# A change to a kernel

A Trainium2 kernel in raw Bass. Each change is traced through the code before it is run; then its result is given, and at the end why.

## The inputs

The reference program's inputs, by name, type and shape:

~~~text
x: float32 [4, 512, 256]
ctx_1024: float32 [4, 512, 256]
g_xattn: float32 [1]
g_ffn: float32 [1]
L0_xattn_Wq: float32 [256, 256]
L0_xattn_bq: float32 [256]
L0_xattn_Wk: float32 [256, 256]
L0_xattn_bk: float32 [256]
L0_xattn_Wv: float32 [256, 256]
L0_xattn_bv: float32 [256]
L0_xattn_Wf: float32 [16, 64]
L0_xattn_bf: float32 [64]
L0_xattn_Wo: float32 [256, 256]
L0_xattn_bo: float32 [256]
L0_ffn_index_b: int32 [512]
L0_ffn_index_t: int32 [512]
L0_ffn_sw1: float32 [128, 256]
L0_ffn_sb1: float32 [128]
L0_ffn_sw2: float32 [128, 256]
L0_ffn_sb2: float32 [128]
L0_ffn_sw3: float32 [256, 128]
L0_ffn_sb3: float32 [256]
L0_ffn_s_ln_g: float32 [128]
L0_ffn_s_ln_b: float32 [128]
L0_ffn_sg_w: float32 [1, 256]
L0_ffn_sg_b: float32 [1]
L0_ffn_eg_w: float32 [8, 256]
L0_ffn_eg_b: float32 [8]
L0_ffn_exp_bias: float32 [8]
L0_ffn_ew1: float32 [8, 128, 256]
L0_ffn_eb1: float32 [8, 128]
L0_ffn_ew2: float32 [8, 128, 256]
L0_ffn_eb2: float32 [8, 128]
L0_ffn_ew3: float32 [8, 256, 128]
L0_ffn_eb3: float32 [8, 256]
L0_ffn_sel_ln_g: float32 [128]
L0_ffn_sel_ln_b: float32 [128]
~~~

## The kernel

This version passes the check below. Parts that the changes do not touch are left out, as marked.

~~~python
from contextlib import ExitStack
import concourse.bass as bass
from concourse import mybir
P = 128
F32 = mybir.dt.float32
F32R = mybir.dt.float32r
BF16 = mybir.dt.bfloat16
I32 = mybir.dt.int32
U32 = mybir.dt.uint32
ALU = mybir.AluOpType
ACT = mybir.ActivationFunctionType
AX_X = mybir.AxisListType.X
LN_EPS = 1e-5
ATT_EPS = 1e-8
def flamingo_block(nc, x, ctx_t, w_q, w_k, w_v, w_o, w_f_diag, rows_a, rows_b, cols, sw12, sw3, w_gate, ew, eb, index,
                   ident, part_mask, out):
    NB, S, D = 4, 512, x.shape[1]
    N = NB * S
    T = S // P
    KD = D // P
    HD, FD = 16, w_f_diag.shape[1] // 8
    PAIRS = D // (2 * HD)
    PG = PAIRS // KD
    H = sw3.shape[0]
    E = w_gate.shape[1] - 1
    EP = E // 2
    MT = index.shape[2]
    M = MT * P
    EC = ew.shape[1]
    ECB = EC // NB
    assert 2 * FD == P and H == P and PG == 4 and T == 4 and MT == 4 and KD == 2 and ECB * NB == EC
    R_BV, R_BF, R_BO, R_GX = 0, D, D + FD, 2 * D + FD
    R_SB, R_GB, R_XB = 0, 2 * H + D, 2 * H + D + E + 1
    C_BQ, C_BK, C_BF, C_SG, C_SB, C_EG, C_EB = 0, 2, 4, 5, 6, 7, 8
    scratch_x1 = nc.dram_tensor("scratch_x1", (N, D), F32).ap()
    scratch_sh = nc.dram_tensor("scratch_sh", (N, D), F32).ap()
    def by_tile(a):
        return a.rearrange("(g p) d -> p g d", p=P)
    def by_k(a):
        return a.rearrange("(k p) n -> p k n", p=P)
    with ExitStack() as ctx:
        def sb(name, shape, dt=F32):
            return ctx.enter_context(nc.sbuf_tensor(name, shape, dt))
        def sb_split(name, shape):
            return sb(name + "_hi", shape, F32R), sb(name + "_lo", shape, F32R)
        def sem(name):
            return ctx.enter_context(nc.semaphore(name))
        wq2, wk2, wv2, wo2 = (sb_split(n, [P, KD, D]) for n in ("wq", "wk", "wv", "wo"))
        wf2 = sb_split("wf", [P, 8 * FD])
        sw12_2 = sb_split("sw12s", [P, KD, 2 * H])
# ... lines 51 to 69 left out
        xs = sb("xs", [P, NB * T, D])
        x1 = xs
        ctx_sb = sb("ctx_sb", [P, KD, S])
        ctx2 = sb_split("ctx", [P, KD, S])
        kT2 = sb_split("kT", [P, KD, S])
        vv = sb("vv", [P, T, D])
        x_cur = sb("x_cur", [P, T, D])
# ... lines 77 to 79 left out
        xnT2 = sb_split("xnT", [P, KD, S])
# ... lines 81 to 105 left out
        nm3 = sb("nm3", [P, T])
        rs3 = sb("rs3", [P, T])
        xg, shg = (qf[:, 2 * n:2 * n + 2, :].rearrange("p a n -> p (a n)").rearrange("p (t d) -> p t d", t=MT)
                   for n in range(2))
        ebs = qf[:, 4:8, :]
        xgn, base, fin = xs[:, 0:4, :], xs[:, 4:8, :], xs[:, 8:12, :]
        acc_h, acc_y = xs[:, 12:16, :], ctx_sb[:].rearrange("p k (n d) -> p (k n) d", d=D)
        part_h = (x_cur[:], at[:].rearrange("p k (n d) -> p (k n) d", d=D))
        part_y = (xn[:], ew_st[:, 0:2, :].rearrange("p k (n d) -> p (k n) d", d=D))
        xgT2 = kT2
        sgm, hum, hzm, znm = (vv[:, n, :].rearrange("p (i h) -> p i h", i=2) for n in range(4))
        zfm = kf_sum[:, S:S + 2 * P].rearrange("p (i q) -> p i q", i=2)
        zTm2 = tuple(a[:, 1, :].rearrange("p (i q) -> p i q", q=P) for a in aT2)
        idx_i = sb("idx_i", [P, 2, MT], I32)
        idf = sb("idf", [P, 8, MT])
        gidx = sb("gidx", [P, MT], U32)
        sidx = sb("sidx", [P, MT], U32)
        stg = sb("stg", [P, MT, 6])
        mvg = sb("mvg", [P, MT, 2])
# ... lines 125 to 146 left out
        bank = [ctx.enter_context(nc.psum_tensor(f"bank{i}", [P, 512], F32)) for i in range(8)]
        down_bank = [bank[n] for n in (5, 6, 7, 5, 6, 7, 5, 6, 0, 1, 2, 3, 5, 6, 7, 0)]
        down_before = [max((v for v in range(u) if down_bank[v] is down_bank[u]), default=None) for u in range(16)]
        def halves(b):
            return b[:].rearrange("p (t d) -> p t d", t=2)
        def quarters(b):
            return b[:].rearrange("p (t d) -> p t d", t=4)
# ... lines 154 to 161 left out
        x_cur_in, cur_ready, held, pool_held, act_held = (
            sem(n) for n in ("x_cur_in", "cur_ready", "held", "pool_held", "act_held"))
        (w_hi, w_lo, ctx0_hi, ctx_hi, ctx_ready, ew_hi, ew_lo, kT_hi, kT_ready, xnT_hi, xnT_ready, qT_hi, qT_ready,
         aT_hi, aT_ready) = (
            sem(n) for n in ("w_hi", "w_lo", "ctx0_hi", "ctx_hi", "ctx_ready", "ew_hi", "ew_lo", "kT_hi", "kT_ready",
                             "xnT_hi", "xnT_ready", "qT_hi", "qT_ready", "aT_hi", "aT_ready"))
        pe_k, pe_v, pe_xt, pe_q, pe_kf, pe_qf, pe_kv, pe_kvt, pe_den, pe_num, pe_wo = (
            sem(n) for n in ("pe_k", "pe_v", "pe_xt", "pe_q", "pe_kf", "pe_qf", "pe_kv", "pe_kvt", "pe_den", "pe_num", "pe_wo"))
        (xn_ready, xb_ready, v_ready, kf_added, kf_ready, kfs_part, kfs_ready, qf_ready, kvs_ready, kvd_zero, kvd_ready,
         den_ready, rden_ready, at_ready, x1_ready) = (
            sem(n) for n in ("xn_ready", "xb_ready", "v_ready", "kf_added", "kf_ready", "kfs_part", "kfs_ready",
                             "qf_ready", "kvs_ready", "kvd_zero", "kvd_ready", "den_ready", "rden_ready", "at_ready",
                             "x1_ready"))
        st2_ready, mv2_ready = (sem(n) for n in ("st2_ready", "mv2_ready"))
        pe_h, pe_zt, pe_y = (sem(n) for n in ("pe_h", "pe_zt", "pe_y"))
        (sg_ready, hu_ready, hz_ready, st3_ready, mv3_ready, ve3_ready, rs3_ready,
         zn_ready, z_hi, zT_ready, sh_ready, yo_ready) = (
            sem(n) for n in ("sg_ready", "hu_ready", "hz_ready", "st3_ready",
                             "mv3_ready", "ve3_ready", "rs3_ready", "zn_ready", "z_hi", "zT_ready", "sh_ready",
                             "yo_ready"))
        idx_step, idx_ready, dve_g, rsg_ready, xgn_ready, pe_xgt, xgT_hi, xgT_ready, pe_gate, gate_added, sc_ready = (
            sem(n) for n in ("idx_step", "idx_ready", "dve_g", "rsg_ready", "xgn_ready", "pe_xgt", "xgT_hi", "xgT_ready",
                             "pe_gate", "gate_added", "sc_ready"))
        rank_ready, route_step, dif_ready, swt_ready, oh_ready, oh3_ready, pe_oht, ohT_ready, pe_eb, ebs_ready = (
            sem(n) for n in ("rank_ready", "route_step", "dif_ready", "swt_ready", "oh_ready", "oh3_ready", "pe_oht",
                             "ohT_ready", "pe_eb", "ebs_ready"))
        cw_ready, base_step = sem("cw_ready"), sem("base_step")
        (h_pick, h_two, h_half, y_pick, y_two, y_half, f_step) = (
            sem(n) for n in ("h_pick", "h_two", "h_half", "y_pick", "y_two", "y_half", "f_step"))
        h_sum, y_sum = sem("h_sum"), sem("y_sum")
        (pe_hm, h_part, hs_ready, sgm_ready, dve_m, ve_m_ready, rsm_ready, znm_ready, pe_ztm, zm_hi, zTm_ready,
# ... lines 193 to 196 left out
        def row(a, n):
            return rows_sb[:, a:a + n]
        def row2(a, n):
            return rows2_sb[:, a:a + n]
        def col(a):
            return cols_sb[:, a:a + 1]
        def bc(a, n):
            return a.unsqueeze(1).to_broadcast([P, n, a.shape[1]])
        def bcl(a, n):
            return a.unsqueeze(2).to_broadcast([P, a.shape[1], n])
        def staged(n, like):
            a = stage[:, n, :]
            return a.rearrange("p (k n) -> p k n", k=like.shape[1]) if len(like.shape) == 3 else a[:, 0:like.shape[1]]
        SPLITS = [(staged(n, w[0]), w, s_, v) for n, (w, s_, v) in enumerate(
# ... lines 211 to 214 left out
        def _(sp):
# ... lines 216 to 218 left out
            for k in range(KD):
                sp.dma_start(ctx_sb[:, k, :], ctx_v[:, k, 0:S]).then_inc((in_ctx_a, in_ctx_b)[k], 16)
            sp.dma_start(xs[:, 0:T, :], xv[:, 0:T, :]).then_inc(in_x0, 16)
            for n in range(1, 4):
                src = (w_v, w_q, w_f_diag)[n - 1]
                sp.dma_start(SPLITS[n][0], src if n == 3 else by_k(src)).then_inc(SPLITS[n][2], 16)
            sp.dma_start(rows_sb[:], rows_a.partition_broadcast(P)).then_inc(in_rows, 16)
            sp.dma_start(rows2_sb[:], rows_b.partition_broadcast(P)).then_inc(in_moe, 16)
# ... lines 227 to 229 left out
            for n in range(3):
                sp.dma_start(eb_st[n * E:n * E + E, :], eb).then_inc(in_moe, 16)
            sp.dma_start(xs[:, T:NB * T, :], xv[:, T:NB * T, :]).then_inc(in_x, 16)
            sp.dma_start(ew_st[:], ew[:, 0:ECB, :]).then_inc(in_ew, 16)
            sp.dma_start(wg_sb[:], by_k(w_gate)).then_inc(in_wg, 16)
            s1, s2, o = by_tile(scratch_x1), by_tile(scratch_sh), by_tile(out)
            def load_cur(b):
                sp.dma_start(x_cur[:], xs[:, bass.ds(b * T, T), :]).then_inc(x_cur_in, 16)
            def load_batch(b):
                sp.wait_ge(ctx_ready, b + 1)
                sp.dma_start(ctx_sb[:], ctx_v[:, :, bass.ds(b * S, S)]).then_inc(in_ctx, 16)
                sp.wait_ge(ew_lo, ECB * b)
                sp.dma_start(ew_st[:], ew[:, bass.ds(b * ECB, ECB), :]).then_inc(in_ew, 16)
            def store_x1(b):
                sp.wait_ge(x1_ready, 2 * b + 2)
                sp.dma_start(s1[:, bass.ds(b * T, T), :], x1[:, bass.ds(b * T, T), :]).then_inc(x1_stored, 16)
            sp.wait_ge(in_x, 16)
            load_cur(1)
            with sp.Fori(1, NB - 1) as b:
                load_batch(b)
                sp.wait_ge(xn_ready, 4 * b + 4)
                load_cur(b + 1)
            load_batch(NB - 1)
            store_x1(0)
            with sp.Fori(0, NB - 1) as b:
                sp.wait_ge(xn_ready, 4 * b + 4 * NB)
                load_cur(b)
                store_x1(b + 1)
            sp.wait_ge(xn_ready, 8 * NB - 4)
            load_cur(NB - 1)
            with sp.Fori(0, NB) as b:
                sp.wait_ge(sh_ready, 2 * b + 4)
                sp.dma_start(s2[:, bass.ds(b * T, T), :], sh).then_inc(sh_stored, 16)
                sp.wait_ge(yo_ready, 2 * b + 4)
                sp.dma_start(o[:, bass.ds(b * T, T), :], yo).then_inc(out_stored, 16)
            sp.wait_ge(scattered, 16 * MT)
        @block.tensor
        def _(pe):
            def mm3(dst, lhs, rhs, start, stop):
                pe.matmul(dst, lhs[0], rhs[0], start=start, stop=False)
                pe.matmul(dst, lhs[1], rhs[0], start=False, stop=False)
                return pe.matmul(dst, lhs[0], rhs[1], start=False, stop=stop)
            def cut(pair, *at):
                return tuple(a[at] for a in pair)
            ALL = slice(None)
            def tok(t):
                return slice(t * P, (t + 1) * P)
            def transposes(src, dst, k, done):
                for t in range(T):
                    last = pe.transpose(dst[:, t * P:(t + 1) * P], src[:, t, k * P:(k + 1) * P], ident_sb[:])
                last.then_inc(done, 1)
            def rows_t(n, waits, into=(bank[0], bank[1])):
                pe.wait_ge(xn_ready, 4 * n + 4)
                for k in range(KD):
                    if waits:
                        pe.wait_ge(xnT_hi, 2 * n - 1 + k)
                    transposes(xn, into[k], k, pe_xt)
            def out_proj(b, dsts):
                pe.wait_ge(aT_ready, 2 * b + 2)
                for n, dst in enumerate(dsts):
                    for t in (2 * n, 2 * n + 1):
                        for k in range(KD):
                            last = mm3(halves(dst)[:, t % 2, :], cut(aT2, ALL, k, tok(t)), cut(wo2, ALL, k),
                                       k == 0, k == KD - 1)
                    last.then_inc(pe_wo, 1)
            def key_features(b, j):
                t, c = j // 2, j % 2
                mm3(bank[2 + j % 4][:], cut(kT2, ALL, c, tok(t)), cut(wf2, ALL), True, True).then_inc(pe_kf, 1)
            def query_features(b, p):
                if p < 4:
                    pe.wait_ge(kf_added, 8 * b + p + 5)
                else:
                    pe.wait_ge(qf_ready, 8 * b + p - 3)
                mm3(bank[2 + p % 4][:], cut(wf2, ALL, slice((p % PG) * P, (p % PG + 1) * P)), cut(qT2, ALL, p // PG),
                    True, True).then_inc(pe_qf, 1)
            def attention(b, first):
                if first:
# ... lines 307 to 318 left out
                for n in range(2):
                    if not first:
                        pe.wait_ge(xnT_hi, 2 * b + 1 + n)
                    for t in (2 * n, 2 * n + 1):
                        for k in range(KD):
# ... lines 324 to 333 left out
                if first:
                    pe.wait_ge(w_lo, W_Q)
                pe.wait_ge(xnT_ready, 2 * b + 2)
                for m in range(KD):
                    pe.wait_ge(kT_hi, 2 * b + 1 + m)
# ... lines 339 to 385 left out
                for n in (1, 0):
                    for c in range(KD):
                        if n:
                            pe.wait_ge(qf_ready, 8 * b + 6 + 2 * c)
                        for g in range(PG):
                            last = pe.matmul(bank[2 + 2 * c + n][32 * g:32 * g + 32, :], kvd[:, KD * n + c, g, :],
                                             qf[:, PG * c + g, :], start=True, stop=True)
                        last.then_inc(pe_den if n else pe_num, 1)
            attention(0, True)
            pe.wait_ge(w_lo, W_O)
            with pe.Fori(1, NB) as b:
                attention(b, False)
            def bias(dst, at_):
                pe.matmul(dst, ones3[:], bias3[:, at_:at_ + 256], start=True, stop=False)
            def ffn_up(b, n):
                for t in (2 * n, 2 * n + 1):
                    dst = halves(bank[6 + n])[:, t % 2, :]
                    bias(dst, R_SB)
                    for k in range(KD):
                        last = mm3(dst, cut(xnT2, ALL, k, tok(t)), cut(sw12_2, ALL, k), False, k == KD - 1)
                last.then_inc(pe_h, 1)
            def up_again(b):
                pe.wait_ge(xnT_ready, 2 * NB + 2 * b + 2)
                for n in range(2):
                    pe.wait_ge(hz_ready, 2 * b - 1 + n)
                    ffn_up(b, n)
            def z_t(b):
                pe.wait_ge(zn_ready, 4 * b + 4)
                for t in range(T):
                    last = pe.transpose(bank[4][:, t * P:(t + 1) * P], zn[:, t, :], ident_sb[:])
                last.then_inc(pe_zt, 1)
            def ffn_down(b):
                pe.wait_ge(zT_ready, b + 1)
                pe.wait_ge(x1_ready, 2 * NB)
                for n in range(2):
                    pe.wait_ge(sh_ready, 2 * b + 1 + n)
                    pe.wait_ge(yo_ready, 2 * b + 1 + n)
                    for t in (2 * n, 2 * n + 1):
                        dst = halves(bank[2 + n])[:, t % 2, :]
                        bias(dst, R_SB + 2 * H)
                        last = mm3(dst, cut(zT2, ALL, tok(t)), cut(sw3_2, ALL), False, True)
                    last.then_inc(pe_y, 1)
            pe.wait_ge(w_lo, W_SW3)
            pe.wait_ge(bf_consts, 3)
            pe.wait_ge(parts, 5)
            pe.wait_ge(xnT_ready, 2 * NB + 2)
            ffn_up(0, 0)
            ffn_up(0, 1)
            rows_t(NB + 1, True)
            out_proj(NB - 1, (bank[2], bank[3]))
            up_again(1)
            with pe.Fori(1, NB - 1) as b:
                rows_t(b + (NB + 1), True)
                z_t(b - 1)
                up_again(b + 1)
                ffn_down(b - 1)
            z_t(NB - 2)
            ffn_down(NB - 2)
            pe.wait_ge(xgn_ready, 1)
            for k in range(KD):
                transposes(xgn, bank[k], k, pe_xgt)
            z_t(NB - 1)
            pe.wait_ge(xgT_hi, KD)
            pe.wait_ge(in_wg, 16)
            pe.wait_ge(hz_ready, 2 * NB)
            for t in range(MT):
                for k in range(KD):
# ... lines 453 to 455 left out
            def expert_up(t, j):
                if t and j < 2:
                    pe.wait_ge(h_pick, 4 * (t - 1) + 2 * j + 2)
                elif t:
                    pe.wait_ge(h_part, 4 * (t - 1) + 2 * j - 2)
                for k in range(KD):
                    last = mm3(bank[j][:], cut(xgT2, ALL, k, tok(t)), cut(ew2, ALL, k * EP + j), k == 0, k == KD - 1)
                last.then_inc(pe_hm, 1)
            def expert_bias(t):
                if t:
                    pe.wait_ge(ebs_ready, t)
                pe.matmul(bank[7][:], ohT[:, t, :], eb3p[:], start=True, stop=True).then_inc(pe_eb, 1)
            def z_expert_t(t):
                pe.wait_ge(znm_ready, t + 1)
                if t:
                    pe.wait_ge(zm_hi, t)
                else:
                    pe.wait_ge(z_hi, NB)
                pe.transpose(bank[4][:, 0:P], znm[:, t % 2, :], ident_sb[:]).then_inc(pe_ztm, 1)
# ... lines 475 to 521 left out
        def _(act):
            act.sem_inc(sh_ready, 2)
            act.sem_inc(sh_stored, 16)
            def weight_hi(n):
                st, w, s_, v = SPLITS[n]
                act.wait_ge(s_, v)
                act.activation(w[0][:], st, ACT.Copy).then_inc(w_hi, 1)
            def split_evac(dst, m, src, hi_sem, b=None):
                kw = {} if b is None else {"bias": b}
                f = ACT.Copy if b is None else ACT.Identity
                act.activation(dst[0][:, m, :], src[:], f, **kw)
                act.activation(full[:, m, :], src[:], f, **kw).then_inc(hi_sem, 1)
            weight_hi(0)
            for k in range(KD):
                act.wait_ge((in_ctx_a, in_ctx_b)[k], 16)
                act.activation(ctx2[0][:, k, :], ctx_sb[:, k, :], ACT.Copy).then_inc(ctx0_hi, 1)
            for n in range(1, 4):
                weight_hi(n)
            def rows_evac(n, low_taken, total, src=(bank[0], bank[1])):
                for k in range(KD):
                    act.wait_ge(pe_xt, 2 * n + 1 + k)
                    act.wait_ge(low_taken, total + k)
                    split_evac(xnT2, k, src[k], xnT_hi)
            def keys_evac(b, first):
                for m in range(KD):
                    act.wait_ge(pe_k, 2 * b + 1 + m)
                    if not first:
                        act.wait_ge(xnT_ready, 2 * b + 1 + m)
                    split_evac(kT2, m, bank[6 + m], kT_hi, col(C_BK + m))
            def output_hi(b, v_total):
                act.wait_ge(pe_v, v_total)
                act.sem_inc(act_held, 1)
                for c in range(KD):
                    act.wait_ge(at_ready, 2 * b + 1 + c)
                    act.activation(aT2[0][:, c, :], at[:, c, :], ACT.Copy).then_inc(aT_hi, 1)
            def expert_hi(b):
                act.wait_ge(in_ew, 16 * b + 16)
                act.sem_inc(act_held, 1)
                for n in range(ECB):
                    act.activation(ew2[0][:, b * ECB + n, :], ew_st[:, n, :], ACT.Copy).then_inc(ew_hi, 1)
            def attention(b, first):
                if first:
                    act.wait_ge(in_rows, 16)
# ... lines 565 to 575 left out
                for m in range(KD):
                    act.wait_ge(pe_q, 2 * b + 1 + m)
                    if first:
                        act.wait_ge(xnT_ready, 1 + m)
                    else:
                        act.wait_ge(kT_ready, 2 * b + 1 + m)
# ... lines 582 to 586 left out
                for p in range(PAIRS):
                    if p == 2:
                        expert_hi(b)
                    if p == 6:
                        act.wait_ge(pe_kv, b + 1)
                        act.activation(kvs[:], quarters(bank[6]), ACT.Copy).then_inc(kvs_ready, 1)
                    act.wait_ge(pe_qf, 8 * b + p + 1)
                    if first and p == 0:
                        act.wait_ge(w_lo, W_SW3)
                    act.activation(qf[:, p, :], bank[2 + p % 4][:], ACT.Relu, bias=col(C_BF)).then_inc(qf_ready, 1)
                rows_evac(b + 1, qT_ready, 2 * b + 1)
                for c in range(KD):
                    act.wait_ge(pe_den, 2 * b + c + 1)
                    if first and c == 0:
                        act.wait_ge(bf_consts, 1)
                    act.activation(at[:, c, :], bank[3 + 2 * c][:], ACT.Identity, bias=att_eps[:]).then_inc(den_ready, 1)
            attention(0, True)
            with act.Fori(1, NB) as b:
                attention(b, False)
            def rows_hi(n):
                for k in range(KD):
                    act.wait_ge(pe_xt, 2 * n + 1 + k)
                    act.activation(xnT2[0][:, k, :], bank[k][:], ACT.Copy).then_inc(xnT_hi, 1)
            def gate_sigmoid(b, n, first=False):
                act.wait_ge(pe_h, 2 * b + 1 + n)
                if not first:
                    act.wait_ge(hz_ready, 2 * b)
                act.activation(sg[:, 2 * n:2 * n + 2, :], halves(bank[6 + n])[:, :, 0:H], ACT.Sigmoid).then_inc(sg_ready, 1)
            def z_evac(b):
                act.wait_ge(pe_zt, b + 1)
                act.activation(z_full, bank[4][:], ACT.Identity, bias=col(C_SB), scale=col(C_SG))
                act.activation(zT2[0], bank[4][:], ACT.Identity, bias=col(C_SB), scale=col(C_SG)).then_inc(z_hi, 1)
            def shared_evac(b):
                for n in range(2):
                    act.wait_ge(pe_y, 2 * b + 1 + n)
                    act.wait_ge(sh_stored, 16 * b + 16)
                    act.activation(sh[:, 2 * n:2 * n + 2, :], halves(bank[2 + n]), ACT.Copy).then_inc(sh_ready, 1)
            output_hi(NB - 1, 2 * NB)
            gate_sigmoid(0, 0, True)
            gate_sigmoid(0, 1, True)
            rows_evac(NB + 1, xnT_ready, 2 * NB + 1)
            gate_sigmoid(1, 0)
            gate_sigmoid(1, 1)
            with act.Fori(1, NB - 1) as b:
                rows_hi(b + (NB + 1))
                z_evac(b - 1)
                gate_sigmoid(b + 1, 0)
                gate_sigmoid(b + 1, 1)
                shared_evac(b - 1)
            z_evac(NB - 2)
            for k in range(KD):
                act.wait_ge(pe_xgt, k + 1)
                act.activation(full[:, k, :], bank[k][:], ACT.Copy)
                act.activation(xgT2[0][:, k, :], bank[k][:], ACT.Copy).then_inc(xgT_hi, 1)
            shared_evac(NB - 2)
            z_evac(NB - 1)
            act.wait_ge(gate_added, 1)
            act.activation(sc[:], lg[:], ACT.Sigmoid).then_inc(sc_ready, 1)
            act.wait_ge(pe_oht, 1)
            act.activation(ohT[:], bank[7][:].bitcast(BF16)[0:3 * E, 0:MT * P].rearrange("p (t q) -> p t q", t=MT),
                           ACT.Copy).then_inc(ohT_ready, 1)
            act.wait_ge(dif_ready, 1)
            act.activation(swt[:, 0, :], dif[:], ACT.Sigmoid).then_inc(swt_ready, 1)
            act.activation(swt[:, 1, :], dif[:], ACT.Sigmoid, scale=-1.0).then_inc(swt_ready, 1)
            shared_evac(NB - 1)
            def pick(t, banks, made, dst, free, done):
                if t >= 2:
                    act.wait_ge(free, t - 1)
                for j in range(2):
                    act.wait_ge(made, EP * t + j + 1)
                    for par in range(2):
                        act.activation(dst[t % 2][:, 2 * j + par, :], halves(banks(j))[:, par, :], ACT.Copy,
                                       scale=oh[:, t, 2 * j + par:2 * j + par + 1]).then_inc(done, 1)
            def pick_hidden(t):
                pick(t, lambda j: bank[j], pe_hm, part_h, hs_ready, h_pick)
            def pick_down(t):
                pick(t, lambda j: down_bank[EP * t + j], pe_ym, part_y, fin_ready, y_pick)
            def expert_bias(t):
                act.wait_ge(pe_eb, t + 1)
                act.activation(ebs[:, t, :], bank[7][:], ACT.Copy).then_inc(ebs_ready, 1)
            def expert_gate(t):
                act.wait_ge(hs_ready, t + 1)
                act.activation(sgm[:, t % 2, :], acc_h[:, 2 * (t % 2), 0:H], ACT.Sigmoid).then_inc(sgm_ready, 1)
            def expert_z(t):
                act.wait_ge(pe_ztm, t + 1)
                if t >= 2:
                    act.wait_ge(zTm_ready, t - 1)
                    act.wait_ge(pe_ym, EP * (t - 1))
                act.activation(zfm[:, t % 2, :], bank[4][:, 0:P], ACT.Identity, bias=col(C_EB), scale=col(C_EG))
                act.activation(zTm2[0][:, t % 2, :], bank[4][:, 0:P], ACT.Identity, bias=col(C_EB), scale=col(C_EG))\
                   .then_inc(zm_hi, 1)
# ... lines 678 to 693 left out
        def _(dve):
            def low(dst, whole, hi, done):
                return dve.tensor_tensor(dst, whole, hi.bitcast(F32), ALU.subtract).then_inc(done, 1)
            def stats(src, st, mv, n, st_sem, mv_sem, total, by_register):
                for t in range(n):
                    last = dve.bn_stats(st[:, t, :], src(t))
                last.then_inc(st_sem, 1)
                aggregate(st, mv, n, st_sem, mv_sem, total, total, by_register)
            def aggregate(st, mv, n, st_sem, mv_sem, st_total, mv_total, by_register):
                dve.wait_ge(st_sem, st_total)
                if by_register:
                    dve.sem_inc(held, 1)
                for t in range(n):
                    last = dve.bn_aggr(mv[:, t, :], st[:, t, :])
                last.then_inc(mv_sem, 1)
                dve.wait_ge(mv_sem, mv_total)
            def weight_lo(n):
                st, w, s_, v = SPLITS[n]
                dve.wait_ge(w_hi, n + 1)
                low(w[1][:], st, w[0][:], w_lo)
            def x_stats(b):
                stats(lambda t: xs[:, T * b + t, :], st1[:, T * b:T * b + T, :], mv1[:, T * b:T * b + T, :], T,
                      st1_ready, mv1_ready, b + 1, False)
                dve.tensor_scalar(ve[:, T * b:T * b + T], mv1[:, T * b:T * b + T, 1], LN_EPS, None, ALU.add)\
                   .then_inc(ve_ready, 1)
                dve.tensor_scalar(nm[:, T * b:T * b + T], mv1[:, T * b:T * b + T, 0], -1.0, None, ALU.mult)\
                   .then_inc(ve_ready, 1)
            def bf16_parts(whole, dst, m1, m2, count):
                for n, m in enumerate((m1, m2)):
                    dve.tensor_copy(dst, whole).then_inc(parts, 1)
                    dve.wait_ge(parts, count + 2 * n + 1)
                    dve.scalar_tensor_tensor(whole, dst, m, whole, ALU.mult, ALU.add).then_inc(parts, 1)
                    dve.wait_ge(parts, count + 2 * n + 2)
                dve.tensor_copy(dst, whole).then_inc(parts, 1)
            dve.sem_inc(yo_ready, 2)
            dve.sem_inc(out_stored, 16)
# ... lines 730 to 734 left out
            def link(sem_, ins):
                step[0] += 1
                ins.then_inc(sem_, 1)
                dve.wait_ge(sem_, step[0])
# ... lines 739 to 755 left out
            dve.wait_ge(tanh_ready, 1)
            dve.tensor_scalar(tbo[:], row(R_BO, D), tanh_g[:, 0:1], None, ALU.mult).then_inc(tbo_ready, 1)
            dve.wait_ge(in_rows, 16)
            dve.wait_ge(kvd_zero, 1)
            def output_lo(b):
                for c in range(KD):
                    dve.wait_ge(aT_hi, 2 * b + c + 1)
                    low(aT2[1][:, c, :], at[:, c, :], aT2[0][:, c, :], aT_ready)
            def residual(b, srcs):
                for n, src in enumerate(srcs):
                    dve.wait_ge(xb_ready, b + 1)
                    dve.wait_ge(pe_wo, 2 * b + 1 + n)
                    rows = bass.ds(b * T + 2 * n, 2)
                    dve.scalar_tensor_tensor(x1[:, rows, :], halves(src), tanh_g[:, 0:1], xs[:, rows, :], ALU.mult, ALU.add)\
                       .then_inc(x1_ready, 1)
            def x1_stats(b):
                dve.wait_ge(x1_ready, 2 * b + 2)
                dve.sem_inc(held, 1)
                stats(lambda t: x1[:, b * T + t, :], st2, mv2, T, st2_ready, mv2_ready, b + 1, True)
                rows = bass.ds(b * T + NB * T, T)
                dve.tensor_scalar(ve[:, rows], mv2[:, :, 1], LN_EPS, None, ALU.add).then_inc(ve_ready, 1)
                dve.tensor_scalar(nm[:, rows], mv2[:, :, 0], -1.0, None, ALU.mult).then_inc(ve_ready, 1)
                dve.wait_ge(ve_ready, 2 * b + 2 * NB + 2)
            def index_rows():
# ... lines 780 to 796 left out
            def attention(b, first):
# ... lines 798 to 822 left out
                for a in range(2):
                    dve.tensor_copy(dst[64 * a:64 * a + 64, :, HD * a:HD * a + HD],
                                    src[64 * a:64 * a + 64, :, HD * a:HD * a + HD]).then_inc(kvd_ready, 1)
                if first:
                    index_rows()
                for c in range(KD):
                    dve.wait_ge(den_ready, 2 * b + c + 1)
                    dve.reciprocal(at[:, c, :], at[:, c, :]).then_inc(rden_ready, 1)
                    dve.wait_ge(rden_ready, 2 * b + c + 1)
                    dve.wait_ge(pe_num, 2 * b + c + 1)
                    dve.tensor_tensor(at[:, c, :], bank[2 + 2 * c][:], at[:, c, :], ALU.mult).then_inc(at_ready, 1)
            attention(0, True)
            with dve.Fori(1, NB) as b:
                attention(b, False)
            output_lo(NB - 1)
            def swiglu(b):
                for n in range(2):
                    dve.wait_ge(sg_ready, 2 * b + 1 + n)
                    two = slice(2 * n, 2 * n + 2)
                    dve.tensor_tensor(hu[:, two, :], halves(bank[6 + n])[:, :, 0:H], sg[:, two, :], ALU.mult)\
                       .then_inc(hu_ready, 1)
                for n in range(2):
                    two = slice(2 * n, 2 * n + 2)
                    dve.wait_ge(hu_ready, 2 * b + 1 + n)
                    dve.tensor_tensor(hz[:, two, :], halves(bank[6 + n])[:, :, H:2 * H], hu[:, two, :], ALU.mult)\
                       .then_inc(hz_ready, 1)
            def swiglu_stats(b):
                dve.wait_ge(hz_ready, 2 * b + 2)
                dve.sem_inc(held, 1)
                stats(lambda t: hz[:, t, :], st3, mv3, T, st3_ready, mv3_ready, b + 1, True)
                dve.tensor_scalar(ve3[:], mv3[:, :, 1], LN_EPS, None, ALU.add).then_inc(ve3_ready, 1)
                dve.tensor_scalar(nm3[:], mv3[:, :, 0], -1.0, None, ALU.mult).then_inc(ve3_ready, 1)
            def swiglu_norm(b, first):
                dve.wait_ge(rs3_ready, b + 1)
                dve.wait_ge(ve3_ready, 2 * b + 2)
                if not first:
                    dve.wait_ge(pe_zt, b)
                for t in range(T):
                    dve.tensor_scalar(zn[:, t, :], hz[:, t, :], nm3[:, t:t + 1], rs3[:, t:t + 1], ALU.add, ALU.mult)\
                       .then_inc(zn_ready, 1)
            def rows_lo(n):
                for k in range(KD):
                    dve.wait_ge(xnT_hi, 2 * n + 1 + k)
                    low(xnT2[1][:, k, :], bank[k][:], xnT2[0][:, k, :], xnT_ready)
            def shared_out(b):
                for n in range(2):
                    dve.wait_ge(sh_ready, 2 * b + 3 + n)
                    dve.wait_ge(out_stored, 16 * b + 16)
                    dve.scalar_tensor_tensor(yo[:, 2 * n:2 * n + 2, :], halves(bank[2 + n]), tanh_g[:, 1:2],
                                             x1[:, bass.ds(b * T + 2 * n, 2), :], ALU.mult, ALU.add).then_inc(yo_ready, 1)
            swiglu(0)
            swiglu_stats(0)
            residual(NB - 1, (bank[2], bank[3]))
            swiglu_norm(0, True)
            x1_stats(NB - 1)
            swiglu(1)
            with dve.Fori(1, NB - 1) as b:
                rows_lo(b + (NB + 1))
                swiglu_stats(b)
                swiglu_norm(b, False)
                swiglu(b + 1)
                shared_out(b - 1)
            step[0] = 0
            dve.wait_ge(xg_in, 16 * MT)
            for t in range(MT):
                last = dve.bn_stats(stg[:, t, :], xg[:, t, :])
            link(dve_g, last)
            for t in range(MT):
                last = dve.bn_aggr(mvg[:, t, :], stg[:, t, :])
            link(dve_g, last)
            link(dve_g, dve.tensor_scalar(veg[:], mvg[:, :, 1], LN_EPS, None, ALU.add))
            link(dve_g, dve.tensor_scalar(nmg[:], mvg[:, :, 0], -1.0, None, ALU.mult))
            swiglu_stats(NB - 1)
            dve.wait_ge(rsg_ready, 1)
            for t in range(MT):
# ... lines 898 to 924 left out
            dve.wait_ge(swt_ready, 2)
            dve.tensor_scalar(cw[:], swt[:], tanh_g[:, 1:2], None, ALU.mult).then_inc(cw_ready, 1)
            def select(t, banks, made, start, acc, done, rest, rest_half, total_sem):
                for j in (2, 3):
# ... lines 929 to 947 left out
            def expert_hidden(t):
# ... lines 949 to 957 left out
                link(dve_m, dve.bn_aggr(mvm[:, t, :], stm[:, t, :]))
                dve.tensor_scalar(vem[:, t:t + 1], mvm[:, t, 1:2], LN_EPS, None, ALU.add).then_inc(ve_m_ready, 1)
                link(dve_m, dve.tensor_scalar(nmm[:, t:t + 1], mvm[:, t, 0:1], -1.0, None, ALU.mult))
            def expert_norm(t):
                i = t % 2
                dve.wait_ge(rsm_ready, t + 1)
                if t >= 2:
                    dve.wait_ge(pe_ztm, t - 1)
                dve.tensor_scalar(znm[:, i, :], hzm[:, i, :], nmm[:, t:t + 1], rsm[:, t:t + 1], ALU.add, ALU.mult)\
                   .then_inc(znm_ready, 1)
            def combine(t):
                select(t, lambda j: down_bank[EP * t + j], pe_ym, ebs[:, t, 2 * H:2 * H + D], acc_y, y_part,
                       part_y, y_half, y_sum).then_inc(f_step, 1)
                dve.wait_ge(f_step, t + 1)
                dve.wait_ge(base_ready, t + 1)
                dve.scalar_tensor_tensor(fin[:, t, :], acc_y[:, 2 * (t % 2), :], cw[:, 0, t:t + 1], base[:, t, :],
                                         ALU.mult, ALU.add).then_inc(fin_ready, 1)
# ... lines 975 to 983 left out
        def _(pool):
# ... lines 985 to 987 left out
            pool.dma_start(pm_sb[:], part_mask).then_inc(in_pm, 16)
            def norm_prepare(n):
                pool.wait_ge(ve_ready, 2 * n + 2)
                pool.sem_inc(pool_held, 1)
                rows = bass.ds(n * T, T)
                pool.tensor_tensor(rs_cur[:], ve[:, rows], neg_half[:, 0:T], ALU.pow).then_inc(cur_ready, 1)
                pool.tensor_tensor(nm_cur[:], nm[:, rows], ones_sb[:, 0:T], ALU.mult).then_inc(cur_ready, 1)
            def norm_rows(n, src):
                pool.wait_ge(cur_ready, 2 * n + 2)
                if src is x_cur:
                    pool.wait_ge(x_cur_in, 16 * n)
                    pool.wait_ge(pe_xt, 2 * n)
                pool.sem_inc(pool_held, 1)
                for t in range(T):
                    pool.tensor_scalar(xn[:, t, :], src[:, t, :], nm_cur[:, t:t + 1], rs_cur[:, t:t + 1],
                                       ALU.add, ALU.mult).then_inc(xn_ready, 1)
                pool.wait_ge(xn_ready, 4 * n + 4)
                pool.sem_inc(pool_held, 1)
            def low(pair, m, b, hi_sem, done):
                pool.wait_ge(hi_sem, 2 * b + 1 + m)
                pool.tensor_tensor(pair[1][:, m, :], full[:, m, :], pair[0][:, m, :].bitcast(F32), ALU.subtract)\
                    .then_inc(done, 1)
            def attention(b, first):
# ... lines 1011 to 1023 left out
                for pair, hi_sem, done in (*(order if first else order[::-1]), (qT2, qT_hi, qT_ready)):
                    if first and pair is qT2:
                        pool.wait_ge(tbo_ready, 1)
                        pool.tensor_tensor(xs[:, rows, :], xs[:, rows, :], bc(tbo[:], T), ALU.add).then_inc(xb_ready, 1)
                    for m in range(KD):
                        low(pair, m, b, hi_sem, done)
                if not first:
                    pool.tensor_tensor(xs[:, rows, :], xs[:, rows, :], bc(tbo[:], T), ALU.add).then_inc(xb_ready, 1)
                    norm_prepare(b + 1)
                pool.wait_ge(kf_ready, 8 * b + 4)
                pool.tensor_tensor(kf_sum[:], kf[:, 0, :], kf[:, 1, :], ALU.add).then_inc(kfs_part, 1)
                for t in (2, 3):
                    pool.wait_ge(kfs_part, 2 * b + t - 1)
                    pool.wait_ge(kf_ready, 8 * b + 2 * t + 2)
                    pool.tensor_tensor(kf_sum[:], kf_sum[:], kf[:, t, :], ALU.add)\
                        .then_inc(kfs_part if t == 2 else kfs_ready, 1)
                if first:
                    norm_prepare(1)
                norm_rows(b + 1, x_cur)
            attention(0, True)
            with pool.Fori(1, NB) as b:
                attention(b, False)
            def rs3_pow(b):
                pool.wait_ge(ve3_ready, 2 * b + 2)
                pool.tensor_tensor(rs3[:], ve3[:], neg_half[:, 0:T], ALU.pow).then_inc(rs3_ready, 1)
            def z_low(b):
                pool.wait_ge(z_hi, b + 1)
                pool.tensor_tensor(zT2[1], z_full, zT2[0].bitcast(F32), ALU.subtract).then_inc(zT_ready, 1)
            def norm(n):
                norm_prepare(n)
                norm_rows(n, x_cur)
            def rows_low(n):
                for m in range(KD):
                    low(xnT2, m, n, xnT_hi, xnT_ready)
            rows_low(NB)
            norm(NB + 1)
            rows_low(NB + 1)
            rs3_pow(0)
            norm(NB + 2)
            norm_prepare(NB + 3)
            z_low(0)
            rs3_pow(1)
            norm_rows(NB + 3, x_cur)
            pool.wait_ge(x1_stored, 16 * NB)
            pool.wait_ge(idx_ready, 1)
            for t in range(MT):
                pool.indirect_dma_start(xg[:, t, :], None, scratch_x1, bass.IndirectOffsetOnAxis(ap=gidx[:, t:t + 1], axis=0))\
                    .then_inc(xg_in, 16)
            z_low(1)
            rs3_pow(2)
            z_low(2)
            pool.wait_ge(dve_g, 3)
            pool.tensor_tensor(rsg[:], veg[:], neg_half[:, 0:MT], ALU.pow).then_inc(rsg_ready, 1)
            rs3_pow(3)
            z_low(3)
            def expert_scale(t):
                pool.wait_ge(ve_m_ready, t + 1)
                pool.tensor_tensor(rsm[:, t:t + 1], vem[:, t:t + 1], neg_half[:, 0:1], ALU.pow).then_inc(rsm_ready, 1)
            def z_expert_low(t):
                pool.wait_ge(zm_hi, t + 1)
                pool.tensor_tensor(zTm2[1][:, t % 2, :], zfm[:, t % 2, :], zTm2[0][:, t % 2, :].bitcast(F32),
                                   ALU.subtract).then_inc(zTm_ready, 1)
            def half(t, part, picked, two, done):
                rows = part[t % 2]
                pool.wait_ge(picked, 4 * t + 4)
                pool.tensor_tensor(rows[:, 0:2, :], rows[:, 0:2, :], rows[:, 2:4, :], ALU.add).then_inc(two, 1)
                pool.wait_ge(two, t + 1)
                pool.tensor_tensor(rows[:, 0, :], rows[:, 0, :], rows[:, 1, :], ALU.add).then_inc(done, 1)
            def half_hidden(t):
                half(t, part_h, h_pick, h_two, h_half)
            def half_down(t):
                half(t, part_y, y_pick, y_two, y_half)
            def base_rows(t):
                if t == 0:
                    pool.wait_ge(cw_ready, 1)
                    pool.wait_ge(shg_in, 16 * MT)
                pool.tensor_scalar(base[:, t, :], shg[:, t, :], cw[:, 1, t:t + 1], 0.0, ALU.mult, ALU.add)\
                    .then_inc(base_step, 1)
                pool.wait_ge(base_step, t + 1)
                pool.tensor_tensor(base[:, t, :], base[:, t, :], xg[:, t, :], ALU.add).then_inc(base_ready, 1)
            def scatter(t):
                pool.wait_ge(fin_ready, t + 1)
                if t == 0:
                    pool.wait_ge(out_stored, 16 * NB + 16)
                pool.indirect_dma_start(out, bass.IndirectOffsetOnAxis(ap=sidx[:, t:t + 1], axis=0), fin[:, t, :], None,
                                        bounds_check=N - 1, oob_is_err=False).then_inc(scattered, 16)
            def gather_shared(t):
                pool.indirect_dma_start(shg[:, t, :], None, scratch_sh, bass.IndirectOffsetOnAxis(ap=gidx[:, t:t + 1], axis=0))\
                    .then_inc(shg_in, 16)
# ... lines 1113 to 1141 left out
def kernel(**inputs):
# ... lines 1143 to 1147 left out
    NB, S, D = a["x"].shape
    HD, FD = a["Wf"].shape
    E, H = a["eb1"].shape
    M = a["index_b"].shape[0]
# ... lines 1152 to 1156 left out
    cols = np.stack([a["bq"][:P], a["bq"][P:], a["bk"][:P], a["bk"][P:], np.tile(a["bf"], 2), a["s_ln_g"],
# ... lines 1158 to 1180 left out
    args = [nc.dram_tensor(k, v.shape, mybir.dt.from_np(v.dtype), kind="ExternalInput").ap() for k, v in arrays.items()]
    out = nc.dram_tensor("out", (NB * S, D), F32, kind="ExternalOutput").ap()
# ... lines 1183 to 1186 left out
~~~

## The check

Each version is built for the chip and then run in the instruction-level simulator with its race detector on. The run must end, and the outputs must be finite and agree with the reference within bounds. A version can fail by a data race, a semaphore race, a deadlock, NaN or inf, wrong values, a read of memory that it has not written, or a refusal by the build. The simulator fills memory that was never written with NaN and refuses most reads of bytes that still belong to an earlier tile. The race detector takes semaphore waits and drains, with what follows from them, as order. Queue order serves between TensorE's matmuls and transposes, except in the row-tile case below; on another engine it does not order a compute instruction's write after an earlier compute instruction's read, whatever the distance. It also counts as data races, when nothing orders them, two engines on one PSUM bank and 32-partition quadrant, reads included; two matmuls from different row tiles of one tiling mode into one bank and quadrant; and two Pool instructions in which different Q7 cores both read or both write the same 16 partitions, the cores being counted from each operand's start partition. A wait on an engine's compute instruction covers its earlier compute instructions. Most reads of SBUF or PSUM bytes last written under another tensor's name are refused, padding included.

## Change 1, to the kernel above

~~~diff
--- before.py
+++ after.py
@@ -112,6 +112,7 @@
         acc_h, acc_y = xs[:, 12:16, :], ctx_sb[:].rearrange("p k (n d) -> p (k n) d", d=D)
         part_h = (x_cur[:], at[:].rearrange("p k (n d) -> p (k n) d", d=D))
         part_y = (xn[:], ew_st[:, 0:2, :].rearrange("p k (n d) -> p (k n) d", d=D))
+        ffn_rows2 = (xnT2, kT2, xnT2, kT2)
         xgT2 = kT2
         sgm, hum, hzm, znm = (vv[:, n, :].rearrange("p (i h) -> p i h", i=2) for n in range(4))
         zfm = kf_sum[:, S:S + 2 * P].rearrange("p (i q) -> p i q", i=2)
@@ -173,7 +174,7 @@
                              "qf_ready", "kvs_ready", "kvd_zero", "kvd_ready", "den_ready", "rden_ready", "at_ready",
                              "x1_ready"))
         st2_ready, mv2_ready = (sem(n) for n in ("st2_ready", "mv2_ready"))
-        pe_h, pe_zt, pe_y = (sem(n) for n in ("pe_h", "pe_zt", "pe_y"))
+        pe_h, pe_zt, pe_y, rows_lo_ready = (sem(n) for n in ("pe_h", "pe_zt", "pe_y", "rows_lo_ready"))
         (sg_ready, hu_ready, hz_ready, st3_ready, mv3_ready, ve3_ready, rs3_ready,
          zn_ready, z_hi, zT_ready, sh_ready, yo_ready) = (
             sem(n) for n in ("sg_ready", "hu_ready", "hz_ready", "st3_ready",
@@ -251,12 +252,10 @@
                 load_cur(b + 1)
             load_batch(NB - 1)
             store_x1(0)
-            with sp.Fori(0, NB - 1) as b:
-                sp.wait_ge(xn_ready, 4 * b + 4 * NB)
-                load_cur(b)
-                store_x1(b + 1)
-            sp.wait_ge(xn_ready, 8 * NB - 4)
-            load_cur(NB - 1)
+            sp.wait_ge(xn_ready, 4 * NB)
+            load_cur(0)
+            with sp.Fori(1, NB) as b:
+                store_x1(b)
             with sp.Fori(0, NB) as b:
                 sp.wait_ge(sh_ready, 2 * b + 4)
                 sp.dma_start(s2[:, bass.ds(b * T, T), :], sh).then_inc(sh_stored, 16)
@@ -402,10 +401,13 @@
                     dst = halves(bank[6 + n])[:, t % 2, :]
                     bias(dst, R_SB)
                     for k in range(KD):
-                        last = mm3(dst, cut(xnT2, ALL, k, tok(t)), cut(sw12_2, ALL, k), False, k == KD - 1)
+                        last = mm3(dst, cut(ffn_rows2[b], ALL, k, tok(t)), cut(sw12_2, ALL, k), False, k == KD - 1)
                 last.then_inc(pe_h, 1)
             def up_again(b):
-                pe.wait_ge(xnT_ready, 2 * NB + 2 * b + 2)
+                if b < 2:
+                    pe.wait_ge(xnT_ready, 2 * NB + 2 * b + 2)
+                else:
+                    pe.wait_ge(rows_lo_ready, 2 * b - 2)
                 for n in range(2):
                     pe.wait_ge(hz_ready, 2 * b - 1 + n)
                     ffn_up(b, n)
@@ -432,15 +434,19 @@
             ffn_up(0, 0)
             ffn_up(0, 1)
             rows_t(NB + 1, True)
+            rows_t(NB + 2, True)
             out_proj(NB - 1, (bank[2], bank[3]))
             up_again(1)
-            with pe.Fori(1, NB - 1) as b:
-                rows_t(b + (NB + 1), True)
-                z_t(b - 1)
-                up_again(b + 1)
-                ffn_down(b - 1)
-            z_t(NB - 2)
-            ffn_down(NB - 2)
+            z_t(0)
+            up_again(2)
+            pe.wait_ge(rows_lo_ready, 2)
+            rows_t(NB + 3, True)
+            ffn_down(0)
+            z_t(1)
+            up_again(3)
+            ffn_down(1)
+            z_t(2)
+            ffn_down(2)
             pe.wait_ge(xgn_ready, 1)
             for k in range(KD):
                 transposes(xgn, bank[k], k, pe_xgt)
@@ -537,21 +543,23 @@
                 act.activation(ctx2[0][:, k, :], ctx_sb[:, k, :], ACT.Copy).then_inc(ctx0_hi, 1)
             for n in range(1, 4):
                 weight_hi(n)
-            def rows_evac(n, low_taken, total, src=(bank[0], bank[1])):
+            def rows_evac(n, low_taken, total, src=(bank[0], bank[1]), dst=xnT2):
                 for k in range(KD):
                     act.wait_ge(pe_xt, 2 * n + 1 + k)
                     act.wait_ge(low_taken, total + k)
-                    split_evac(xnT2, k, src[k], xnT_hi)
+                    split_evac(dst, k, src[k], xnT_hi)
             def keys_evac(b, first):
                 for m in range(KD):
                     act.wait_ge(pe_k, 2 * b + 1 + m)
                     if not first:
                         act.wait_ge(xnT_ready, 2 * b + 1 + m)
                     split_evac(kT2, m, bank[6 + m], kT_hi, col(C_BK + m))
-            def output_hi(b, v_total):
+            def output_hi(b, v_total, between=None):
                 act.wait_ge(pe_v, v_total)
                 act.sem_inc(act_held, 1)
                 for c in range(KD):
+                    if c and between is not None:
+                        between()
                     act.wait_ge(at_ready, 2 * b + 1 + c)
                     act.activation(aT2[0][:, c, :], at[:, c, :], ACT.Copy).then_inc(aT_hi, 1)
             def expert_hi(b):
@@ -606,7 +614,7 @@
             def rows_hi(n):
                 for k in range(KD):
                     act.wait_ge(pe_xt, 2 * n + 1 + k)
-                    act.activation(xnT2[0][:, k, :], bank[k][:], ACT.Copy).then_inc(xnT_hi, 1)
+                    act.activation(ffn_rows2[n - NB][0][:, k, :], bank[k][:], ACT.Copy).then_inc(xnT_hi, 1)
             def gate_sigmoid(b, n, first=False):
                 act.wait_ge(pe_h, 2 * b + 1 + n)
                 if not first:
@@ -621,18 +629,23 @@
                     act.wait_ge(pe_y, 2 * b + 1 + n)
                     act.wait_ge(sh_stored, 16 * b + 16)
                     act.activation(sh[:, 2 * n:2 * n + 2, :], halves(bank[2 + n]), ACT.Copy).then_inc(sh_ready, 1)
-            output_hi(NB - 1, 2 * NB)
-            gate_sigmoid(0, 0, True)
-            gate_sigmoid(0, 1, True)
-            rows_evac(NB + 1, xnT_ready, 2 * NB + 1)
+            def first_gates():
+                gate_sigmoid(0, 0, True)
+                gate_sigmoid(0, 1, True)
+                rows_evac(NB + 1, xnT_ready, 2 * NB + 1, dst=kT2)
+            output_hi(NB - 1, 2 * NB, first_gates)
+            rows_hi(NB + 2)
             gate_sigmoid(1, 0)
             gate_sigmoid(1, 1)
-            with act.Fori(1, NB - 1) as b:
-                rows_hi(b + (NB + 1))
-                z_evac(b - 1)
-                gate_sigmoid(b + 1, 0)
-                gate_sigmoid(b + 1, 1)
-                shared_evac(b - 1)
+            z_evac(0)
+            gate_sigmoid(2, 0)
+            gate_sigmoid(2, 1)
+            rows_hi(NB + 3)
+            shared_evac(0)
+            z_evac(1)
+            gate_sigmoid(3, 0)
+            gate_sigmoid(3, 1)
+            shared_evac(1)
             z_evac(NB - 2)
             for k in range(KD):
                 act.wait_ge(pe_xgt, k + 1)
@@ -837,12 +850,10 @@
             output_lo(NB - 1)
             def swiglu(b):
                 for n in range(2):
+                    two = slice(2 * n, 2 * n + 2)
                     dve.wait_ge(sg_ready, 2 * b + 1 + n)
-                    two = slice(2 * n, 2 * n + 2)
                     dve.tensor_tensor(hu[:, two, :], halves(bank[6 + n])[:, :, 0:H], sg[:, two, :], ALU.mult)\
                        .then_inc(hu_ready, 1)
-                for n in range(2):
-                    two = slice(2 * n, 2 * n + 2)
                     dve.wait_ge(hu_ready, 2 * b + 1 + n)
                     dve.tensor_tensor(hz[:, two, :], halves(bank[6 + n])[:, :, H:2 * H], hu[:, two, :], ALU.mult)\
                        .then_inc(hz_ready, 1)
@@ -863,7 +874,8 @@
             def rows_lo(n):
                 for k in range(KD):
                     dve.wait_ge(xnT_hi, 2 * n + 1 + k)
-                    low(xnT2[1][:, k, :], bank[k][:], xnT2[0][:, k, :], xnT_ready)
+                    rows2 = ffn_rows2[n - NB]
+                    low(rows2[1][:, k, :], bank[k][:], rows2[0][:, k, :], rows_lo_ready)
             def shared_out(b):
                 for n in range(2):
                     dve.wait_ge(sh_ready, 2 * b + 3 + n)
@@ -872,16 +884,20 @@
                                              x1[:, bass.ds(b * T + 2 * n, 2), :], ALU.mult, ALU.add).then_inc(yo_ready, 1)
             swiglu(0)
             swiglu_stats(0)
+            rows_lo(NB + 2)
             residual(NB - 1, (bank[2], bank[3]))
             swiglu_norm(0, True)
+            swiglu(1)
             x1_stats(NB - 1)
-            swiglu(1)
-            with dve.Fori(1, NB - 1) as b:
-                rows_lo(b + (NB + 1))
-                swiglu_stats(b)
-                swiglu_norm(b, False)
-                swiglu(b + 1)
-                shared_out(b - 1)
+            swiglu_stats(1)
+            swiglu_norm(1, False)
+            swiglu(2)
+            rows_lo(NB + 3)
+            swiglu_stats(2)
+            shared_out(0)
+            swiglu_norm(2, False)
+            swiglu(3)
+            shared_out(1)
             step[0] = 0
             dve.wait_ge(xg_in, 16 * MT)
             for t in range(MT):
@@ -996,6 +1012,7 @@
                 pool.wait_ge(cur_ready, 2 * n + 2)
                 if src is x_cur:
                     pool.wait_ge(x_cur_in, 16 * n)
+                if src is not xs:
                     pool.wait_ge(pe_xt, 2 * n)
                 pool.sem_inc(pool_held, 1)
                 for t in range(T):
@@ -1049,21 +1066,21 @@
             def z_low(b):
                 pool.wait_ge(z_hi, b + 1)
                 pool.tensor_tensor(zT2[1], z_full, zT2[0].bitcast(F32), ALU.subtract).then_inc(zT_ready, 1)
-            def norm(n):
-                norm_prepare(n)
-                norm_rows(n, x_cur)
             def rows_low(n):
                 for m in range(KD):
-                    low(xnT2, m, n, xnT_hi, xnT_ready)
+                    low(ffn_rows2[n - NB], m, n, xnT_hi, xnT_ready)
+            def norm_x1(n):
+                norm_rows(n, x1[:, (n - NB) * T:(n - NB) * T + T, :])
             rows_low(NB)
-            norm(NB + 1)
+            for n in (NB + 1, NB + 2):
+                norm_prepare(n)
+                norm_x1(n)
             rows_low(NB + 1)
             rs3_pow(0)
-            norm(NB + 2)
+            z_low(0)
             norm_prepare(NB + 3)
-            z_low(0)
             rs3_pow(1)
-            norm_rows(NB + 3, x_cur)
+            norm_x1(NB + 3)
             pool.wait_ge(x1_stored, 16 * NB)
             pool.wait_ge(idx_ready, 1)
             for t in range(MT):
~~~

### Trace

1. The diff in order.
- `ffn_rows2 = (xnT2, kT2, xnT2, kT2)`: FFN row buffers per batch.
- New semaphore `rows_lo_ready`.
- SP: drops `load_cur` for x1 batches 1 to 3 and keeps `load_cur(0)`; stores stay.
- PE: `ffn_up` reads `ffn_rows2[b]`; `up_again` waits change; the loop is unrolled, with `rows_t(6)` before `out_proj` and `rows_t(7)` after `up_again(2)`.
- ACT: `rows_evac` gets `dst`, `output_hi` gets `between`, `rows_hi` writes `ffn_rows2`, and the sequence is unrolled.
- DVE: `swiglu` is interleaved per half, `rows_lo` signals the new semaphore, and the order is unrolled.
- Pool: norms 5 to 7 read x1 directly, `pe_xt` is waited for any source except `xs`, and `rows_low` and the tail are reordered.

2. SP. Loads into `x_cur`: batches 1, 2, 3, then 0, so `x_cur_in` reaches 64. The last waiter is `norm_rows(4, x_cur)`, which wants 64. `load_cur(0)` waits `xn_ready` 16, so `norm_rows(3)` has read `x_cur`, and `store_x1(0)` before it waited `x1_ready` 2. Stores 1, 2, 3 wait `x1_ready` 4, 6, 8; `x1_stored` ends at 64, as Pool expects.

3. Does Pool read x1 before it is written? `norm_x1(5)` reads `xs[:, 4:8]`. It waits `cur_ready` 12, behind `ve_ready` 12, which is the end of DVE `x1_stats(1)`; that waited `x1_ready` 4. For n=7, `ve_ready` 16 comes from `x1_stats(3)`, after `x1_ready` 8. Ordered.

4. `xn` reuse. A slice is not the object `xs`, so `pe_xt` 10, 12, 14 are waited for n=5, 6, 7. These are the ends of `rows_t(4)`, `(5)`, `(6)`. `rs_cur` is rewritten only after `norm_rows` waited its own `xn_ready`.

5. Later writes over x1. `base` (4:8) is written by Pool, which waited `xn_ready` 24 itself. `fin` (8:12) and `acc_h` (12:16) are written by DVE, which has passed `rows_lo(6)` and `rows_lo(7)`. Their `xnT_hi` follows `pe_xt`, which follows `xn_ready` 28 and 32. The new Pool reads are therefore closed before these writes.

6. First writes of `kT2` as FFN rows. ACT `rows_evac(5, ..., dst=kT2)` waits `pe_xt` 11, 12, and PE is then past `key_features(3, *)`. `kT_ready` for batch 3 was waited in ACT's attention, so Pool's low read is done. `full` is overwritten after `xnT_ready` 9, 10, which is `rows_low(4)`. Pool `rows_low(5)` writes `kT2[1]` after `xnT_hi` 11, 12 and raises `xnT_ready` to 12; `up_again(1)` waits exactly 12.

7. Is bank 0/1 overwritten too early? `rows_t(6)` waits `xnT_hi` 11, 12; rows 5 are read from the banks by ACT alone, and the signal follows the second read. Rows 6 are read by ACT (`xnT_hi` 13, 14) and then DVE (`rows_lo_ready` 1, 2). PE waits `rows_lo_ready` 2 before `rows_t(7)`. ACT reads bank k first and DVE after its signal, so the two never share a bank. Rows 7 are consumed by `rows_lo_ready` 4, waited in `up_again(3)`, before the `xgn` transposes.

8. Rows 6 into `xnT2`. The old contents are read by `ffn_up(0, *)`, before `rows_t(6)` on PE, and by Pool `rows_low(4)`, covered by `xnT_ready` 10 on ACT. Rows 7 into `kT2`: `ffn_up(1)` precedes `rows_t(7)`, and Pool's read of the hi half is covered by `xnT_ready` 12 on PE. The later `xgT2` write to `kT2` follows `pe_xgt`, issued after `ffn_up(3)`. All four versions are separated.

9. Can `first_gates` inside `output_hi` lock up? ACT holds `aT_hi` 8 until `pe_h` 2, `pe_xt` 12 and `xnT_ready` 10. PE issues `ffn_up(0)` and `rows_t(5)` before `out_proj(3)`, the only later waiter on `aT_ready` 8. `rows_t(5)` needs `xn_ready` 24, from Pool `norm_x1(5)` behind `ve_ready` 12. The DVE attention body is partly left out, but total `ve_ready` from `x1_stats` forces batches 0 to 2 there, only batch 3 being printed later. `rows_t(6)` likewise needs `ve_ready` 14. DVE blocked in `output_lo(3)` is needed by none of these.

10. `swiglu` with halves interleaved. Half 0: `hu`, wait `hu_ready` 2b+1, `hz`; half 1 the same. `hz_ready` 2b+1 means bank 6 is free, and PE `ffn_up(b+1, 0)` waits that value. `gate_sigmoid(b+1, *)` waits `hz_ready` 2b+2 before writing `sg`. DVE then uses bank 7 while PE writes bank 6.

11. `swiglu(1)` now directly follows `swiglu_norm(0)`, with `x1_stats(3)` moved behind. Does writing `hz` race with the norm's read of `hz`? Before the first `hz` write DVE waits `hu_ready` 3, raised by a later DVE instruction, which covers the norm. The `hu` write itself follows the `hz_ready` 2 wait of `swiglu_stats(0)`. `swiglu(2)` and `swiglu(3)` repeat this with 5 and 7.

12. `zn` and statistics. `swiglu_norm(1)` and `(2)` wait `pe_zt` 1 and 2. `rs3_pow(1)` waits `ve3_ready` 4, reached after `swiglu_norm(0)`. `ve3` is rewritten after DVE waited `rs3_ready`.

13. `z_full`, `zT2` and bank 4. ACT runs `shared_evac(0)` (`pe_y` 2, behind `zT_ready` 1) before `z_evac(1)`, and `shared_evac(1)` before `z_evac(2)`. PE runs `ffn_down(0)` before `z_t(1)`, and `ffn_down(1)` before `z_t(2)`; each waits `zT_ready`, after ACT's bank 4 reads.

14. Banks 2 and 3: `ffn_down(0)` waits `x1_ready` 8, so `residual(3)` has read them. `ffn_down(1)` waits `sh_ready` 3, 4 and `yo_ready` 3, 4, given by `shared_evac(0)` and `shared_out(0)`, both ahead of the batch-3 gates and `swiglu(3)`.

15. Tail schedule. PE: `up_again(1)`, `z_t(0)` (`zn_ready` 4, needing `rs3_pow(0)`, after `rows_low(5)`), `up_again(2)` (`hz_ready` 3, 4), `rows_t(7)`. Pool: `z_low(0)` needs `z_evac(0)`; `norm_prepare(7)` needs `x1_stats(3)`; `rs3_pow(1)` needs `swiglu_stats(1)`; then `norm_x1(7)`. None needs `rows_t(7)`. DVE `swiglu_norm(2)` needs `rs3_pow(2)`, behind `z_low(1)`, `z_evac(1)`, `z_t(1)` and `zn_ready` 8: already given. `x1_stored` 64 needs only `x1_ready` 8. SP output stores then give `sh_stored` 32 and `out_stored` 32. No cycle.

16. Semaphores and operands. The changed tail raises `xnT_ready` only from Pool and `rows_lo_ready` only from DVE. All indices into `ffn_rows2` are Python integers 0 to 3, since the callers are unrolled. The new operands are fp32 SBUF for Pool. Definitions of `sg`, `z_full` and their neighbours are left out, so aliasing there stays unseen. The earlier sigmoids still follow PE's last attention matmul through `pe_h`.

17. Weighing. No printed line leaves a conflict or a cycle. The riskiest access is the rewrite of `kT2` and `xnT2` by alternate batches, closed by `pe_xt` after `ffn_up` and by `xnT_ready`; next is the `hz` rewrite, closed by the `hu_ready` wait. The forecast is a pass, with residual risk in unseen aliases.

Verdict before the run: it passes the check (chance of passing: 86 in 100).

### Result

The version passed the check.

## Why change 1 passed

A near version failed with a semaphore race:

~~~text
SemaphoreRace: DVE (I-1978) increments semaphore 148:xnT_ready from 12 to 13 and is not ordered after PE (I-722)'s wait for it >= 12, which can be met by Pool (I-2537) (incremented it to 11), Pool (I-2539) (incremented it to 12) and also by Pool (I-2537) (incremented it to 11) and this update: on hardware the wait may pass after either.
~~~

From that version to this one:

~~~diff
--- before.py
+++ after.py
@@ -175,5 +175,5 @@
                              "x1_ready"))
         st2_ready, mv2_ready = (sem(n) for n in ("st2_ready", "mv2_ready"))
-        pe_h, pe_zt, pe_y = (sem(n) for n in ("pe_h", "pe_zt", "pe_y"))
+        pe_h, pe_zt, pe_y, rows_lo_ready = (sem(n) for n in ("pe_h", "pe_zt", "pe_y", "rows_lo_ready"))
         (sg_ready, hu_ready, hz_ready, st3_ready, mv3_ready, ve3_ready, rs3_ready,
          zn_ready, z_hi, zT_ready, sh_ready, yo_ready) = (
@@ -405,5 +405,8 @@
                 last.then_inc(pe_h, 1)
             def up_again(b):
-                pe.wait_ge(xnT_ready, 2 * NB + 2 * b + 2)
+                if b < 2:
+                    pe.wait_ge(xnT_ready, 2 * NB + 2 * b + 2)
+                else:
+                    pe.wait_ge(rows_lo_ready, 2 * b - 2)
                 for n in range(2):
                     pe.wait_ge(hz_ready, 2 * b - 1 + n)
@@ -437,5 +440,5 @@
             z_t(0)
             up_again(2)
-            pe.wait_ge(xnT_ready, 2 * NB + 6)
+            pe.wait_ge(rows_lo_ready, 2)
             rows_t(NB + 3, True)
             ffn_down(0)
@@ -873,5 +876,5 @@
                     dve.wait_ge(xnT_hi, 2 * n + 1 + k)
                     rows2 = ffn_rows2[n - NB]
-                    low(rows2[1][:, k, :], bank[k][:], rows2[0][:, k, :], xnT_ready)
+                    low(rows2[1][:, k, :], bank[k][:], rows2[0][:, k, :], rows_lo_ready)
             def shared_out(b):
                 for n in range(2):
~~~

The weak place is `up_again(1)`, where PE waits for `xnT_ready` 12 before `ffn_up` reads `kT2`. The change issues `rows_t(NB + 2, True)` ahead of that wait. `pe_xt` 13 therefore lets ACT run `rows_hi(NB + 2)`, and `xnT_hi` 13 lets DVE run `rows_lo(NB + 2)`. Nothing in that chain waits for Pool's second `rows_low(NB + 1)` increment.

In the near version `low(rows2[1][:, k, :], bank[k][:], rows2[0][:, k, :], xnT_ready)` made DVE (I-1978) a second incrementer. The message shows the wait of PE (I-722) met either by Pool (I-2537) and Pool (I-2539), or by Pool (I-2537) and DVE. In the second case `kT2[1][:, 1, :]` might still be unwritten by Pool (not run on a chip).

Here DVE signals `rows_lo_ready`. The bank reuse waits `pe.wait_ge(rows_lo_ready, 2)`, and `up_again(2)` and `up_again(3)` wait for 2 and 4, so only Pool's increments can bring `xnT_ready` to 12. The kernel before the change shared `xnT_ready` safely, because its `rows_t(6)` stood behind `up_again(1)` on PE.

The deciding rule is that an increment which a wait does not count, and which could meet it in place of one that it counts, must be ordered after the wait or after the increments that it counts; the message shows such a case.

The trace in hindsight. The forecast was right. Step 16 holds the deciding fact, "raises xnT_ready only from Pool and rows_lo_ready only from DVE", but only as an inventory. It never asks whether DVE's signal could come before PE's wait for 12, which is what the near version's run exposes. Steps 6 to 8 close the buffer and bank reuse with correct counts: `xnT_ready` 9, 10 and 12, `xnT_hi` 11 to 14, and `rows_lo_ready` 2 and 4. Step 17 ranks the `kT2`/`xnT2` rewrite first, while the near failure lay in the signalling. Step 9 infers the placement of `x1_stats` from partly omitted attention lines, and step 16 leaves aliases of `sg` and `z_full` open. The pass settles both for the checker.

To carry over. When a change moves a producer's trigger ahead of another engine's wait, check whether the semaphore it raises is also counted by that wait. If an increment that the wait does not count could meet it in place of one that it counts, and is ordered neither after the wait nor after the increments that it counts, the wait no longer names whose data is ready.
